# A change to a kernel

A Trainium2 kernel in raw Bass. Each change is traced through the code before it is run; then its result is given, and at the end why.

## The inputs

The reference program's inputs, by name, type and shape:

~~~text
L0_attn_x: float32 [4, 1024, 128]
L0_attn_Wqkv: float32 [128, 384]
L0_attn_Wo: float32 [128, 128]
L0_attn_conv_w: float32 [128, 7]
L0_ffn_gate_W: float32 [128, 8]
L0_ffn_W1: float32 [8, 128, 64]
L0_ffn_b1: float32 [8, 64]
L0_ffn_W2: float32 [8, 64, 128]
L0_ffn_b2: float32 [8, 128]
L0_ffn_Ws1: float32 [128, 64]
L0_ffn_bs1: float32 [64]
L0_ffn_Ws2: float32 [64, 128]
L0_ffn_bs2: float32 [128]
L0_ffn_route_scale: float32 []
~~~

## The kernel

This version passes the check below. Parts that the changes do not touch are left out, as marked.

~~~python
from contextlib import ExitStack
import numpy as np
import concourse.bass as bass
from concourse import mybir
F32 = mybir.dt.float32
BF16 = mybir.dt.bfloat16
ALU = mybir.AluOpType
ACT = mybir.ActivationFunctionType
AX_X = mybir.AxisListType.X
P = 128
HEADS = 8
HD = P // HEADS
# ... lines 13 to 15 left out
T = 1024
NT = T // P
HALF = 512
TPH = HALF // P
EPS = 1e-5
# ... lines 21 to 38 left out
FILL_FRONT = 5
FILL_X3, FILL_C4, FILL_LOGITS = 10, 4, 8
CH = 5
N_DMA = 16
# ... lines 43 to 47 left out
N_PRODUCTS = (4, 8, 11)
N_SOFTMAX_STEPS = 5
N_FIRST_STEPS = 4
N_SUMS, N_SIDE = 4, 2
N_FRONT = 3
# ... lines 53 to 58 stand in the diff
    return b * per_batch + n
def filled(b, use, half):
    return upto(b, N_PSA_FULL, PSA_AHEAD + 2 * use + half + 1)
def psF_bank(u, use):
    return upto(u, N_FRONT + N_HIDDEN, use) % 2
def freed(b, use, half):
    return upto(b, N_PSA_FREE, PSA_AHEAD + 2 * (use - (use > PSA_SCORES_T)) + half + 1)
class Chain:
    def __init__(self, sem, per_batch):
        self.sem, self.per_batch = sem, per_batch
    def start(self, eng, b):
        self.eng, self.b, self.n = eng, b, 0
    def __call__(self, ins):
        self.n += 1
        ins.then_inc(self.sem, 1)
        self.eng.wait_ge(self.sem, upto(self.b, self.per_batch, self.n))
    def done(self):
        assert self.n == self.per_batch, (self.n, self.per_batch)
def block_kernel(nc, x, Wqkv, Wo, conv_w, gate_W, W1, b1, W2, b2, Ws1, bs1, Ws2, bs2, route_scale, out):
    B = x.shape[0]
    x_tok = x.rearrange("b (j p) c -> b p j c", p=P)
    out_tok = out.rearrange("b (j p) c -> b p j c", p=P)
    with ExitStack() as ctx:
        def sb(name, shape, dt=F32):
            return ctx.enter_context(nc.sbuf_tensor(name, shape, dt))
        def psum(name, shape, dt=F32):
            return ctx.enter_context(nc.psum_tensor(name, shape, dt))
        def sem(name):
            return ctx.enter_context(nc.semaphore(name))
# ... lines 88 to 96 left out
        gate_sel = sb("gate_sel", [24, 4, P], BF16)
        table_load = sb("table_load", [P, 1])
        neg_half = sb("neg_half", [P, NT])
# ... lines 100 to 109 left out
        x_res = sb("x_res", [P, NT, P])
        xn = sb("xn", [P, NT, P])
        x2 = sb("x2", [P, NT, P])
        xn3 = sb("xn3", [P, NT, P])
# ... lines 114 to 116 left out
        mv = sb("mv", [P, NT, 2])
        neg_mean = sb("neg_mean", [P, 3, NT])
        var1, rstd1, nmr1 = sb("var1", [P, NT]), sb("rstd1", [P, NT]), sb("nmr1", [P, NT])
        ss2, var2, rstd2 = sb("ss2", [P, NT]), sb("var2", [P, NT]), sb("rstd2", [P, NT])
        ss3, var3, rstd3, nmr3 = sb("ss3", [P, NT]), sb("var3", [P, NT]), sb("rstd3", [P, NT]), sb("nmr3", [P, NT])
# ... lines 122 to 139 left out
        tapT = [sb(f"tapT{i}", [P, T]) for i in range(3)]
# ... lines 141 to 143 left out
        low_terms = space[:, n_terms:n_terms + T].rearrange("p (j c) -> p j c", c=P)
        hT = space[:, n_terms + T:n_terms + 2 * T]
        scoresT = space[:, 7 * T:8 * T]
        assert n_terms + 2 * T <= 8 * T
        x3T = sb("x3T", [P, T])
# ... lines 149 to 154 stand in the diff
        hid = sb("hid", [P, CH, T])
        y_out = sb("y_out", [P, NT, P])
        psA = psum("psA", [P, 2, HALF])
        psG = psum("psG", [P, 2, HALF])
        psH = psum("psH", [P, HALF])
        psY = psum("psY", [P, HALF])
        psF = psum("psF", [P, 2, HALF])
        wqkv_ld, conv_ld, wo_ld, ffn_ld = sem("wqkv_ld"), sem("conv_ld"), sem("wo_ld"), sem("ffn_ld")
        x_in_ld, x_res_ld, out_stored = sem("x_in_ld"), sem("x_res_ld"), [sem(f"out_stored{h}") for h in range(2)]
        pool_set, zeros_set, consts_ready = sem("pool_set"), sem("zeros_set"), sem("consts_ready")
        ident_ready = sem("ident_ready")
        w_zeroed, w_means, w_centred = sem("w_zeroed"), sem("w_means"), sem("w_centred")
        stats1 = sem("stats1")
        bn_done = sem("bn_done")
        first_step, first_var = sem("first_step"), sem("first_var")
        first_rstd, first_normed = sem("first_rstd"), sem("first_normed")
        ln1_ready, ln2_ready, ln3_ready, ln4_ready = sem("ln1_ready"), sem("ln2_ready"), sem("ln3_ready"), sem("ln4_ready")
        ln1_step, ln2_step, ln3_step, ln4_step = sem("ln1_step"), sem("ln2_step"), sem("ln3_step"), sem("ln4_step")
        xn_ready = sem("xn_ready")
        psA_full, psA_free, scores_read = sem("psA_full"), sem("psA_free"), sem("scores_read")
        k_feat, q_feat = sem("k_feat"), sem("q_feat")
        fk_ready, fq_ready = sem("fk_ready"), sem("fq_ready")
        kv_summed, kv_ready = sem("kv_summed"), sem("kv_ready")
        prod_ready, group_summed = sem("prod_ready"), sem("group_summed")
        logit_ready, prob_ready, softmax_step = sem("logit_ready"), sem("prob_ready"), sem("softmax_step")
        v_shifted, low_ready, low_used = sem("v_shifted"), sem("low_ready"), sem("low_used")
        terms_ready, terms_summed = sem("terms_ready"), sem("terms_summed")
        tap_scaled, sums_added, side_added = sem("tap_scaled"), sem("sums_added"), sem("side_added")
        first_ld, first_xn = [sem(f"first_ld{h}") for h in range(2)], [sem(f"first_xn{h}") for h in range(2)]
        first_turned, first_products, first_taps, first_added = sem("first_turned"), sem("first_products"), sem("first_taps"), sem("first_added")
        hT_ready, y_ready = sem("hT_ready"), sem("y_ready")
        ss2_ready, x2_ready, ss3_ready, xn3_ready = sem("ss2_ready"), sem("x2_ready"), sem("ss3_ready"), sem("xn3_ready")
        front_full, front_free = sem("front_full"), sem("front_free")
        hidden_full, hidden_free = sem("hidden_full"), sem("hidden_free")
# ... lines 189 to 196 stand in the diff
            return tile // TPH, bass.ts(tile % TPH, P)
        def first_bank(use, half):
            return {PSA_K: psA, PSA_Q: psF, PSA_V: psG, PSA_FK_TOK: psF}[use][:, half, :]
        def first_count(use, half):
            return 7 + half if use == PSA_V else 3 + 2 * half + (use == PSA_Q)
        def first_tap(tap):
            return (convT[0][:], tapT[0][:], tapT[1][:], tapT[2][:], gate_shared[:], x3T[:], hid[:, 0, :])[tap]
        def tap_home(b, tap):
            return (convT[b % 2], tapT[0], tapT[1], tapT[2], kexp, qexp, tapT[0])[tap][:]
        def product(eng, s, q, t0=0, t1=T):
            off = TERMS[SLOTS * q + s]
# ... lines 208 to 213 stand in the diff
            if u < 2 * B - 1:
                return psF[:, psF_bank(u, use), :]
            return psY[:] if use == C4 else psH[:]
        def last_chunk(u, c):
            return N_HIDDEN * (u - (2 * B - 2)) + c
        def hidden_bank(u, c):
            if u < 2 * B - 2:
                return psF[:, psF_bank(u, N_FRONT + c), :]
            return (psF[:, 0, :], psF[:, 1, :], psY[:], psA[:, 0, :])[LAST_BANKS[last_chunk(u, c)]]
        def attended(half):
            return psH[:] if half else psY[:]
        def outputs(u):
            if u < 2 * B - 3:
                return psG[:, 0, :] if u % 2 else psY[:]
            return psY[:] if u == 2 * B - 1 else psA[:, u % 2, :]
        def output_tile(u, n):
            return (psH if u == 2 * B - 1 and n >= TPH // 2 else outputs(u))[:, bass.ts(n, P)]
        def end_parts(u):
            return [range(0, TPH // 2), range(TPH // 2, TPH)] if u == 2 * B - 1 else [range(TPH)]
        def turned_gates(u):
            return (psG[0:24, 1, :] if u < 2 * B - 1 else psH[0:24, :]).bitcast(BF16)[:, 0:HALF]
        block = ctx.enter_context(nc.Block())
        @block.sync
        def _(sp):
            for half in range(2):
                tiles = slice(half * TPH, (half + 1) * TPH)
                sp.dma_start(x_in[:, tiles], x_tok[0][:, tiles]).then_inc(first_ld[half], 16)
# ... lines 241 to 243 left out
            sp.dma_start(x_res[:], x_tok[0]).then_inc(x_res_ld, 16)
# ... lines 245 to 264 left out
            def load_residual(b):
                sp.wait_ge(x2_ready, upto(b, NT, 0))
                sp.dma_start(x_res[:], x_tok[b]).then_inc(x_res_ld, 16)
# ... lines 268 to 275 left out
            def store(u):
                for part in end_parts(u):
                    sp.wait_ge(out_ready[u % 2], upto(u // 2, TPH, part[-1] + 1))
                    tiles = slice(u % 2 * TPH + part[0], u % 2 * TPH + part[-1] + 1)
                    sp.dma_start(out_tok[u // 2][:, tiles], y_out[:, tiles]).then_inc(out_stored[u % 2], 16)
# ... lines 281 to 292 left out
            for half in range(2):
                sp.wait_ge(out_stored[half], upto(B, N_DMA, half * N_DMA))
        N_FFN_LD = 16 * 12
        @block.gpsimd
        def _(pool):
# ... lines 298 to 323 left out
            def more_constants():
# ... lines 325 to 335 left out
                nc.gpsimd.memset(neg_half[0:1, 0:1], -0.5).then_inc(consts_ready, 1)
# ... lines 337 to 343 left out
            def first_conv(half):
                cols = bass.ts(half, HALF)
                for tap in range(1, TAPS):
# ... lines 347 to 349 left out
                    nc.gpsimd.tensor_tensor(convT[0][:, cols], convT[0][:, cols], first_tap(tap)[:, cols],
                                            ALU.add).then_inc(first_added, 1)
            def gate_constants():
# ... lines 353 to 358 left out
                nc.gpsimd.memset(neg_half[0:1, 0:1], -0.5).then_inc(consts_ready, 1)
            def rstd_of(var, src, scale, rstd, step, value, cols):
                nc.gpsimd.tensor_scalar(var[:, cols], src, scale, EPS, ALU.mult, ALU.add).then_inc(step, 1)
                pool.wait_ge(step, value)
                return nc.gpsimd.tensor_tensor(rstd[:, cols], var[:, cols], neg_half[:, cols], ALU.pow)
            def first_rstds():
                for half in range(2):
                    cols = slice(half * TPH, (half + 1) * TPH)
                    pool.wait_ge(first_var, half + 1)
                    nc.gpsimd.tensor_tensor(rstd1[:, cols], var1[:, cols], neg_half[:, cols],
                                            ALU.pow).then_inc(first_rstd, 1)
            def ln1(b):
# ... lines 371 to 374 left out
                rstd_of(var1, mv[:, :, 1], 1.0, rstd1, ln1_step, upto(b - 1, 2, 1), slice(0, NT)).then_inc(ln1_step, 1)
                pool.wait_ge(ln1_step, upto(b - 1, 2, 2))
                nc.gpsimd.tensor_tensor(nmr1[:], neg_mean[:, b % 3, :], rstd1[:], ALU.mult).then_inc(ln1_ready, 1)
            def add_tap(b, into, tap, added):
                nc.gpsimd.dma_start(tap_home(b, into), tap_home(b, tap), accum_op=ALU.add).then_inc(added, N_DMA)
# ... lines 380 to 383 left out
            def sum_taps_second(b):
                pool.wait_ge(tap_scaled, upto(b - 1, TAPS, 6))
                pool.wait_ge(sums_added, N_DMA * upto(b - 1, N_SUMS, 1))
                add_tap(b, 0, 4, sums_added)
                pool.wait_ge(side_added, N_DMA * upto(b - 1, N_SIDE, 1))
                add_tap(b, 2, 5, side_added)
            def sum_taps_third(b):
                pool.wait_ge(tap_scaled, upto(b - 1, TAPS, 7))
                pool.wait_ge(sums_added, N_DMA * upto(b - 1, N_SUMS, 2))
                add_tap(b, 0, 6, sums_added)
                pool.wait_ge(sums_added, N_DMA * upto(b - 1, N_SUMS, 3))
                pool.wait_ge(side_added, N_DMA * upto(b - 1, N_SIDE, 2))
                add_tap(b, 0, 2, sums_added)
            def ln2(u):
                pool.wait_ge(ss2_ready, u + 1)
                cols = slice(u % 2 * TPH, (u % 2 + 1) * TPH)
                rstd_of(var2, ss2[:, cols], 1.0 / P, rstd2, ln2_step, u + 1, cols).then_inc(ln2_ready, 1)
            def ln3(u):
                pool.wait_ge(ss3_ready, u + 1)
                cols = slice(u % 2 * TPH, (u % 2 + 1) * TPH)
                rstd_of(var3, ss3[:, cols], 1.0 / P, rstd3, ln3_step, upto(u, 2, 1), cols).then_inc(ln3_step, 1)
# ... lines 405 to 410 stand in the diff
                for i, part in enumerate(end_parts(u)):
                    pool.wait_ge(ss4_ready, u + 1 + i)
                    cols = slice(u % 2 * TPH + part[0], u % 2 * TPH + part[-1] + 1)
                    rstd_of(var4, ss4[:, cols], 1.0 / P, rstd4, ln4_step, u + 1 + i, cols).then_inc(ln4_ready, 1)
            def add_residual(u):
                tiles = slice(0, TPH)
                pool.wait_ge(out_scaled, u // 2 + 1)
                nc.gpsimd.tensor_tensor(y_out[:, tiles, :], y_out[:, tiles, :], x2[:, tiles, :],
                                        ALU.add).then_inc(out_ready[0], TPH)
# ... lines 420 to 424 left out
            for b in range(B + 1):
                attn, ffn, more = b < B, b >= 1, b < B - 1
                u0, u1 = 2 * b - 2, 2 * b - 1
                if ffn:
# ... lines 429 to 431 left out
                if attn and b:
                    sum_taps_second(b)
                if more:
                    ln1(b + 1)
                if ffn and attn:
                    ln3(u1)
                if attn and b:
                    sum_taps_third(b)
                if ffn and attn:
# ... lines 441 to 444 left out
                    first_conv(1)
                if attn:
                    ln2(2 * b)
                if more:
                    sum_taps_first(b + 1)
# ... lines 450 to 456 stand in the diff
        @block.scalar
        def _(act):
            def copy(dst, src):
                return nc.scalar.activation(dst, src, ACT.Copy)
            def evacuate(b, use, half, dst):
                act.wait_ge(psA_full, filled(b, use, half))
                copy(dst, psA[:, half, :]).then_inc(psA_free, 1)
            def normalise1(b, tiles=range(NT)):
                act.wait_ge(ln1_ready, upto(b - 1, 1, 1))
                act.wait_ge(psA_free, freed(b - 2, PSA_X, 1))
                for j in tiles:
                    nc.scalar.activation(xn[:, j, :], x_in[:, j, :], ACT.Identity, bias=nmr1[:, j:j + 1],
                                         scale=rstd1[:, j:j + 1]).then_inc(xn_ready, 1)
            def first_normalise():
                act.wait_ge(first_normed, 1)
                for j in range(TPH):
                    last = nc.scalar.activation(xn[:, j, :], x_in[:, j, :], ACT.Identity, bias=nmr1[:, j:j + 1],
                                                scale=rstd1[:, j:j + 1])
                last.then_inc(first_xn[0], 1)
# ... lines 476 to 478 left out
            def first_evacuations():
                for half in range(2):
                    first_evacuate(PSA_K, half, kT[:, PRE + half * HALF:PRE + (half + 1) * HALF])
                    first_evacuate(PSA_Q, half, qT[:, bass.ts(half, HALF)])
                for half in range(2):
                    first_evacuate(PSA_V, half, vT[:, VPRE + half * HALF:VPRE + (half + 1) * HALF])
# ... lines 485 to 492 left out
            def evacuate_x(b):
                if b >= 2:
                    act.wait_ge(y_ready, upto(b - 1, 2, 0))
# ... lines 496 to 506 left out
            def scale_taps(b, taps):
                for tap in taps:
# ... lines 509 to 518 left out
                    elif tap == 6:
                        act.wait_ge(sums_added, N_DMA * upto(b - 1, N_SUMS, 1))
                    nc.scalar.activation(tap_home(b, tap), vT[:, VPRE - tap:VPRE - tap + T], ACT.Copy,
                                         scale=cw[:, TAPS - 1 - tap:TAPS - tap]).then_inc(tap_scaled, 1)
            def key_parts(b):
                act.wait_ge(psA_free, freed(b - 1, PSA_Q, 1))
                if b >= 2:
                    act.wait_ge(sums_added, N_DMA * upto(b - 1, N_SUMS, 0))
# ... lines 527 to 551 left out
            def norm2(u):
                act.wait_ge(y_ready, u + 1)
                for n, j in enumerate(unit_tiles(u)):
                    last = nc.scalar.activation(squares[:, j, :], attended(u % 2)[:, bass.ts(n, P)], ACT.Square,
                                                accum_out=ss2[:, j:j + 1])
                last.then_inc(ss2_ready, 1)
            def norm3_squares(u):
                for n, j in enumerate(unit_tiles(u)):
                    act.wait_ge(x2_ready, upto(u, TPH, n + 1))
                    last = nc.scalar.activation(squares[:, j, :], x2_of(u)[:, j, :], ACT.Square,
                                                bias=neg_mean[:, u // 2 % 3, j:j + 1], accum_out=ss3[:, j:j + 1])
                last.then_inc(ss3_ready, 1)
            def normalise3(u):
                act.wait_ge(ln3_ready, u + 1)
                for j in unit_tiles(u):
                    last = nc.scalar.activation(xn3[:, j, :], x2_of(u)[:, j, :], ACT.Identity, bias=nmr3[:, j:j + 1],
                                                scale=rstd3[:, j:j + 1])
                last.then_inc(xn3_ready, 1)
# ... lines 570 to 580 left out
            def hidden(u, chunks):
                if u == 0:
                    act.wait_ge(ffn_ld, N_FFN_LD)
                for c in chunks:
                    act.wait_ge(hidden_full, upto(u, N_HIDDEN, c + 1))
                    nc.scalar.activation(hid[:, c, half_cols(u)], hidden_bank(u, c), ACT.Gelu,
                                         bias=b1c[:, c:c + 1]).then_inc(hidden_free, 1)
# ... lines 588 to 590 left out
            def gates_expert_major(u):
                act.wait_ge(gates_turned, u + 1)
                copy(gT[:, u % 2, :], turned_gates(u)).then_inc(gT_ready, 1)
            def gate_rows(u):
                act.wait_ge(gT_ready, u + 1)
                copy(hid[0:24, 4, half_cols(u)], gT[:, u % 2, :]).then_inc(shared_ready, 1)
            def norm4(u):
# ... lines 598 to 600 left out
                for i, part in enumerate(end_parts(u)):
                    act.wait_ge(experts_summed, u + 1 + i)
                    for n in part:
                        j = unit_tiles(u)[n]
                        last = nc.scalar.activation(kept[:, n, :], output_tile(u, n), ACT.Square,
                                                    accum_out=ss4[:, j:j + 1])
                    last.then_inc(ss4_ready, 1)
            def scale_outputs(u):
                if u >= 2:
                    act.wait_ge(out_stored[0], upto(u // 2, N_DMA, 0))
                act.wait_ge(ln4_ready, u + 1)
                for j in range(TPH):
                    last = nc.scalar.activation(y_out[:, j, :], outputs(u)[:, bass.ts(j, P)], ACT.Copy,
                                                scale=rstd4[:, j:j + 1])
                last.then_inc(out_scaled, 1)
# ... lines 616 to 622 left out
            for b in range(B + 1):
                attn, ffn, more = b < B, b >= 1, b < B - 1
                u0, u1 = 2 * b - 2, 2 * b - 1
                if attn:
# ... lines 627 to 642 left out
                    if ffn:
                        normalise3(u1)
                        hidden(u0, range(2, 4))
# ... lines 646 to 650 left out
                    if ffn:
# ... lines 652 to 654 left out
                    if more:
                        evacuate_x(b + 1)
                        evacuate_k(b + 1)
                    if ffn:
                        hidden(u1, range(0, 2))
                    if ffn:
                        norm4(u0)
                    if more:
                        evacuate_q(b + 1)
                    if ffn:
                        scale_outputs(u0)
                    if ffn:
                        hidden(u1, range(2, 4))
                        shared_hidden(u1)
                        gates_expert_major(u1)
                        gate_rows(u1)
                    if more:
                        key_parts(b + 1)
                        query_parts(b + 1)
                    norm2(2 * b)
# ... lines 675 to 682 stand in the diff
                    if more:
                        token_major_v(b + 1)
                        token_major_fk(b + 1)
                        norm3_squares(2 * b)
                        norm2(2 * b + 1)
                        scale_taps(b + 1, range(4, 5))
                        normalise3(2 * b)
                        if ffn:
# ... lines 691 to 704 stand in the diff
                    shared_hidden(u1)
                    gate_rows(u1)
                    norm4(u0 - 1)
                    norm4(u0)
                    norm4(u1)
        @block.vector
        def _(dve):
            nc.vector.memset(w1[:, 4 * P:5 * P], 0.0).then_inc(w_zeroed, 1)
            nc.vector.memset(w2[:, 4, :], 0.0).then_inc(w_zeroed, 1)
            nc.vector.memset(hid[0:32, 4, :], 1.0)
            nc.vector.memset(hid[32:HID, 4, :], 0.0)
            nc.vector.memset(ksum_sel[:], 0.0).then_inc(zeros_set, 1)
            def first_norm():
                first_chain.start(dve, 0)
                for half in range(2):
                    dve.wait_ge(first_ld[half], N_DMA)
                    tiles = range(half * TPH, (half + 1) * TPH)
                    cols = slice(half * TPH, (half + 1) * TPH)
                    for j in tiles:
                        last = nc.vector.bn_stats(bn[:, j, :], x_in[:, j, :])
                    first_chain(last)
                    for j in tiles:
                        last = nc.vector.bn_aggr(mv[:, j, :], bn[:, j, :])
                    first_chain(last)
                    nc.vector.tensor_scalar(var1[:, cols], mv[:, cols, 1], EPS, None, ALU.add).then_inc(first_var, 1)
                for half in range(2):
                    cols = slice(half * TPH, (half + 1) * TPH)
                    dve.wait_ge(first_rstd, half + 1)
                    nc.vector.scalar_tensor_tensor(out=nmr1[:, cols], in0=mv[:, cols, 0], scalar=-1.0,
                                                   in1=rstd1[:, cols], op0=ALU.mult,
                                                   op1=ALU.mult).then_inc(first_normed, 1)
                dve.wait_ge(first_normed, 2)
                for j in range(TPH, NT):
                    last = nc.vector.tensor_scalar(xn[:, j, :], x_in[:, j, :], rstd1[:, j:j + 1], nmr1[:, j:j + 1],
                                                   ALU.mult, ALU.add)
                last.then_inc(first_xn[1], 1)
                nc.vector.tensor_scalar(neg_mean[:, 0, :], mv[:, :, 0], -1.0, None, ALU.mult)
                for half in range(2):
                    dve.wait_ge(psA_full, filled(-1, PSA_X, half))
                    nc.vector.tensor_copy(xnT[0][:, bass.ts(half, HALF)], psA[:, half, :]).then_inc(first_turned, 1)
            def stats(b):
                dve.wait_ge(x_in_ld, upto(b, N_DMA, 0))
                for j in range(NT):
                    last = nc.vector.bn_stats(bn[:, j, :], x_in[:, j, :])
                last.then_inc(bn_done, 1)
                dve.wait_ge(bn_done, upto(b - 1, 1, 1))
                for j in range(NT):
                    last = nc.vector.bn_aggr(mv[:, j, :], bn[:, j, :])
                last.then_inc(stats1, 1)
            def centre_weights():
# ... lines 755 to 759 left out
                nc.vector.tensor_reduce(row_mean[:, 1:1 + CH], w2[:], AX_X, ALU.add).then_inc(w_means, 1)
                dve.wait_ge(w_means, 1)
                nc.vector.tensor_scalar(row_mean[:], row_mean[:], 1.0 / P, None, ALU.mult).then_inc(w_means, 1)
# ... lines 763 to 766 left out
            def key_features(b):
                dve.wait_ge(k_feat, upto(b, 1, 1))
                nc.vector.scalar_tensor_tensor(out=fkT[:], in0=kexp[:], scalar=1.0, in1=fkT[:], op0=ALU.min,
                                               op1=ALU.add, accum_out=ksum[:]).then_inc(fk_ready, 1)
            def query_features(b):
                dve.wait_ge(q_feat, upto(b, 1, 1))
                nc.vector.scalar_tensor_tensor(out=fqT[:], in0=qexp[:], scalar=1.0, in1=fqT[:], op0=ALU.min,
                                               op1=ALU.add).then_inc(fq_ready, 1)
            def products(b, s, beside=lambda n: None):
                if s == 0 and b:
                    dve.wait_ge(psA_free, freed(b - 1, PSA_Q, 1))
                if s == 1:
                    dve.wait_ge(y_ready, upto(b, 2, 0))
# ... lines 780 to 791 left out
            def linear_state(b, beside):
# ... lines 793 to 796 left out
                nc.vector.tensor_tensor(kv[:], psY[:, 0:P], head_mask[:], ALU.mult).then_inc(kv_ready, 1)
# ... lines 798 to 823 left out
            def weigh_low(b):
                dve.wait_ge(low_ready, upto(b, 1, 1))
                for half, src in enumerate((psH, psY)):
                    tiles = slice(half * TPH, (half + 1) * TPH)
# ... lines 828 to 832 left out
            def weigh(b, j, beside):
# ... lines 834 to 838 left out
                def term(m0, m1, src):
                    w = prob[:, j, m0:m1, :].unsqueeze(3).to_broadcast([P, m1 - m0, HEADS, HD])
                    dst = terms[:, j % TERM_BUFS, m0:m1, :].rearrange("p m (h d) -> p m h d", d=HD)
                    return nc.vector.tensor_tensor(dst, src.rearrange("p m (h d) -> p m h d", d=HD), w, ALU.mult)
# ... lines 843 to 852 left out
            def add_conv(b, half):
                dve.wait_ge(terms_summed, upto(b, NT, TPH * (half + 1)))
                if b:
                    dve.wait_ge(sums_added, N_DMA * upto(b - 1, N_SUMS, N_SUMS))
                else:
                    dve.wait_ge(first_added, (TAPS - 1) * (half + 1))
                cols = bass.ts(half, HALF)
                nc.vector.tensor_tensor(hT[:, cols], psH[:], convT[b % 2][:, cols], ALU.add).then_inc(hT_ready, 1)
            def residual(u, beside=lambda n: None):
                b, half = u // 2, u % 2
                dve.wait_ge(x_res_ld, upto(b, N_DMA, 16))
                dve.wait_ge(ln2_ready, u + 1)
                if 0 < b < B - 1:
                    dve.wait_ge(out_ready[half], upto(b, TPH, 0))
                for j in range(half * TPH, (half + 1) * TPH):
                    nc.vector.scalar_tensor_tensor(out=x2_of(u)[:, j, :], in0=attended(half)[:, bass.ts(j % TPH, P)],
# ... lines 869 to 874 stand in the diff
                m1, c1, m2, c2, msum, mrec = (t[:] for t in gmax)
                tt, ts, red = nc.vector.tensor_tensor, nc.vector.tensor_scalar, nc.vector.tensor_reduce
                rec, copy = nc.vector.reciprocal, nc.vector.tensor_copy
                def spread(t):
                    return t.unsqueeze(2).to_broadcast(bc)
                for n in steps:
# ... lines 881 to 884 left out
                    if n == 0:
                        ins = ts(den_, gexp[:], 1.0, None, ALU.add)
                    elif n == 1:
                        ins = rec(sig, den_)
                    elif n == 2:
                        ins = ts(score, sig, rscale[:], None, ALU.mult)
                    elif n == 3:
                        ins = red(m1, score, AX_X, ALU.max)
                    elif n == 4:
                        ins = tt(eq, score, spread(m1), ALU.is_equal)
                    elif n == 5:
                        ins = tt(cand, eq, first_pref[:], ALU.mult)
                    elif n == 6:
                        ins = red(c1, cand, AX_X, ALU.max)
                    elif n == 7:
                        ins = tt(one1, cand, spread(c1), ALU.is_equal)
                    elif n == 8:
                        ins = nc.vector.scalar_tensor_tensor(out=rest, in0=one1, scalar=-BIG, in1=score,
                                                             op0=ALU.mult, op1=ALU.add)
                    elif n == 9:
# ... lines 905 to 911 left out
                    elif n == 13:
                        ins = tt(one2, cand, spread(c2), ALU.is_equal)
                    elif n == 14:
                        ins = tt(both, one1, one2, ALU.add)
                    elif n == 15:
                        ins = tt(both, both, score, ALU.mult)
                    elif n == 16:
                        ins = tt(msum, m1, m2, ALU.add)
                    elif n == 17:
                        ins = rec(mrec, msum)
                    elif n == 18:
                        ins = tt(g, both, spread(mrec), ALU.mult)
                    elif n == 19:
# ... lines 925 to 927 left out
                    elif n == 20:
                        ins = tt(rest, g, gparts[:, :, 0, :], ALU.subtract)
                    elif n == 21:
                        ins = copy(gparts[:, :, 1, :], rest)
                    elif n == 22:
                        ins = tt(cand, rest, gparts[:, :, 1, :], ALU.subtract)
                    else:
                        ins = copy(gparts[:, :, 2, :], cand)
                    ins.then_inc(gate_step, 1)
            def gate_hidden(u, chunks):
                cols = bass.ts(u % 2, HALF)
                for c in chunks:
# ... lines 940 to 946 stand in the diff
                    dve.wait_ge(out_stored[u % 2], upto(u // 2, N_DMA, 0))
                for i, part in enumerate(end_parts(u)):
                    dve.wait_ge(ln4_ready, u + 1 + i)
                    for n in part:
                        j = u % 2 * TPH + n
                        nc.vector.scalar_tensor_tensor(out=y_out[:, j, :], in0=output_tile(u, n), scalar=rstd4[:, j:j + 1],
                                                       in1=x2_of(u)[:, j, :], op0=ALU.mult,
                                                       op1=ALU.add).then_inc(out_ready[u % 2], 1)
# ... lines 955 to 957 left out
            for b in range(B + 1):
                attn, ffn, more = b < B, b >= 1, b < B - 1
                u0, u1 = 2 * b - 2, 2 * b - 1
                if attn:
# ... lines 962 to 966 left out
                    if more and b:
# ... lines 968 to 970 left out
                def gate_step_of(u, first):
                    def beside(n):
                        if attn and ffn:
                            gates(u, (first + n,))
                    return beside
                if attn and not more:
# ... lines 977 to 984 stand in the diff
                    linear_state(b, gate_step_of(u0, 3 if more else 0))
                    if b == 0:
                        stats(b + 1)
                        centre_weights()
                        dve.wait_ge(consts_ready, 2)
                    if ffn:
                        gates(u0, range(5 if more else 2, 24))
                    softmax_logits(b)
                    if ffn:
                        gate_hidden(u0, range(0, 4))
                    softmax_weights(b)
                    weigh_low(b)
                    for j in range(NT):
# ... lines 998 to 1010 stand in the diff
                else:
                    gates(u0, range(0, 24))
                    done = 0
                    for c, step in enumerate(LAST_GATE_STEPS):
# ... lines 1015 to 1023 left out
        def _(pe):
            def claim_psA(b, use, half):
# ... lines 1026 to 1028 left out
                elif use == PSA_SCORES and b == 0:
                    pe.wait_ge(psA_free, freed(b, PSA_V_TOK, half))
                elif use == PSA_V_TOK:
# ... lines 1032 to 1034 left out
            def turn(b, use, src):
                for j in range(NT):
                    h, cols = bank(j)
# ... lines 1038 to 1079 left out
            def linear_state(b, first):
                if not first:
                    pe.wait_ge(x2_ready, upto(b, NT, -TPH))
# ... lines 1083 to 1086 left out
            def sum_heads(b, s):
# ... lines 1088 to 1093 left out
                for half in range(2):
                    if s == 0:
                        claim_psA(b, PSA_SCORES, half)
                    cols = bass.ts(half, HALF)
# ... lines 1098 to 1112 left out
            def low(b):
                pe.wait_ge(kv_ready, b + 1)
                if b:
                    pe.wait_ge(x2_ready, upto(b, NT, 0))
# ... lines 1117 to 1120 left out
            def sum_terms(b, j):
# ... lines 1122 to 1124 left out
                elif j == TPH:
                    pe.wait_ge(hT_ready, upto(b, 2, 1))
                dst = psH[:, bass.ts(j % TPH, P)]
# ... lines 1128 to 1133 left out
            def output(b, half):
# ... lines 1135 to 1137 left out
                for j in range(TPH * half, TPH * (half + 1)):
                    dst = attended(half)[:, bass.ts(j % TPH, P)]
                    pe.matmul(dst, hT[:, bass.ts(j, P)], wo[:], start=True, stop=False)
                    ins = pe.matmul(dst, xnT[b % 2][:, bass.ts(j, P)], ident[:], is_transpose=True, start=False, stop=True)
                ins.then_inc(y_ready, 1)
            def unit_tiles(u):
                return range(u % 2 * TPH, (u % 2 + 1) * TPH)
            def half_cols(u):
                return bass.ts(u % 2, HALF)
            def turn_x3(u):
                if u == 2 * B - 1:
                    pe.wait_ge(front_free, upto(u, N_FRONT, 0))
                elif u:
# ... lines 1151 to 1157 stand in the diff
            def gate_logits(u):
                if 0 < u < 2 * B - 1:
                    pe.wait_ge(hidden_free, upto(u, N_HIDDEN, 0))
                if u < 2 * B - 2 and u % 2:
                    keep_busy(FILL_C4, front(u, C4))
                pe.wait_ge(front_free, upto(u, N_FRONT, 1))
                pe.matmul(front(u, C4), w1[:, 4 * P:5 * P], x3T[:, half_cols(u)], start=True, stop=True).then_inc(front_full, 1)
            def turn_logits(u):
                if u < 2 * B - 2 and u % 2:
                    keep_busy(FILL_LOGITS, front(u, LOGITS))
                pe.wait_ge(front_free, upto(u, N_FRONT, 2))
                for n, j in enumerate(unit_tiles(u)):
                    ins = pe.transpose(front(u, LOGITS)[:, bass.ts(n, EXPERTS)], gate_shared[0:EXPERTS, bass.ts(j, P)],
                                       ident[0:EXPERTS, 0:EXPERTS])
                ins.then_inc(front_full, 1)
            def hidden(u, chunks):
                for c in chunks:
                    k = last_chunk(u, c)
                    if k in (2, 3):
                        pe.wait_ge(front_free, upto(u + 1, N_FRONT, 2))
                    elif k > 3:
                        before = max(i for i in range(k) if LAST_BANKS[i] == LAST_BANKS[k])
                        pe.wait_ge(hidden_free, upto(2 * B - 2, N_HIDDEN, before + 1))
                    elif k >= 0:
                        pe.wait_ge(front_free, upto(u, N_FRONT, N_FRONT - k))
                    elif c >= 2:
                        pe.wait_ge(hidden_free, upto(u, N_HIDDEN, c - 1))
                    else:
                        pe.wait_ge(front_free, upto(u, N_FRONT, c + 2))
                    pe.matmul(hidden_bank(u, c), w1[:, bass.ts(c, P)], x3T[:, half_cols(u)],
                              start=True, stop=True).then_inc(hidden_full, 1)
            def gates_expert_major(u):
# ... lines 1190 to 1193 left out
                for n in range(TPH):
                    ins = pe.transpose(dst[:, bass.ts(n, P)], gparts[:, n].rearrange("p a e -> p (a e)"), identb[:])
                ins.then_inc(gates_turned, 1)
            def spread_gates(u, chunks):
                for c in chunks:
                    if c == 0 and u == 0:
                        pe.wait_ge(consts_ready, 3)
                    if c == 0 and u % 2 == 0 and 0 < u < 2 * B - 2:
# ... lines 1202 to 1210 stand in the diff
                elif u % 2 == 0:
                    pe.wait_ge(low_used, u // 2 + 2)
                pe.wait_ge(hidden_free, upto(u, N_HIDDEN, 4))
                pe.wait_ge(shared_ready, upto(u, 2, 2))
                for n in tiles:
                    j = u % 2 * TPH + n
                    for c in (CH - 1, *range(CH - 1)):
                        if n == tiles[0] and c < CH - 1:
                            pe.wait_ge(gated, upto(u, 4, c + 1))
                        ins = pe.matmul(output_tile(u, n), hid[:, c, bass.ts(j, P)], w2[:, c, :],
                                        start=(c == CH - 1), stop=(c == CH - 2))
                    if n in [part[-1] for part in end_parts(u)]:
                        ins.then_inc(experts_summed, 1)
            def keep_busy(n, bank=psH):
                for k in range(n):
                    pe.transpose(bank[:, bass.ts(k % TPH, P)], ident[:], ident[:])
            pe.wait_ge(ident_ready, 1)
            keep_busy(WARM_UP, psG[:, 0, :])
# ... lines 1229 to 1231 left out
            for b in range(B + 1):
                attn, ffn, more = b < B, b >= 1, b < B - 1
                u0, u1 = 2 * b - 2, 2 * b - 1
                if attn:
# ... lines 1236 to 1267 left out
                    if ffn:
                        spread_gates(u0, range(0, 2))
                        gate_logits(u1)
                        spread_gates(u0, range(2, 4))
                        turn_logits(u1)
                    if more:
                        project_k(b + 1)
                    if ffn:
                        hidden(u1, range(0, 2))
                    if b == 0:
                        project_q(b + 1)
                    if ffn:
                        experts_out(u0)
                    if b == 0:
                        keep_busy(FIRST_FILL_TERMS, psG[:, 1, :])
                    for j in range(NT):
                        if ffn:
                            if j == 2:
                                hidden(u1, range(2, 4))
                            if j == 4:
                                gates_expert_major(u1)
                            if j in (5, 6):
                                spread_gates(u1, range(2 * (j - 5), 2 * (j - 4)))
                        if more:
# ... lines 1292 to 1294 left out
                                project_v(b + 1)
                        sum_terms(b, j)
                        if j == TPH:
                            output(b, 0)
                    output(b, 1)
# ... lines 1300 to 1319 stand in the diff
                    spread_gates(u0, range(0, 2))
                    hidden(u1, (0,))
                    spread_gates(u0, (2,))
# ... lines 1323 to 1336 stand in the diff
def kernel(**inputs):
    import concourse.bacc as bacc
    from concourse.bass_utils import run_bass_kernel_spmd
    nc = bacc.Bacc("TRN2", target_bir_lowering=False, num_devices=1)
    arrays, args = {}, []
# ... lines 1342 to 1352 left out
~~~

## The check

Each version is built for the chip and then run in the instruction-level simulator with its race detector on. The run must end, and the outputs must be finite and agree with the reference within bounds. A version can fail by a data race, a semaphore race, a deadlock, NaN or inf, wrong values, a read of memory that it has not written, or a refusal by the build. The simulator fills memory that was never written with NaN and refuses most reads of bytes that still belong to an earlier tile.

## Change 1, to the kernel above

~~~diff
--- before.py
+++ after.py
@@ -53,6 +53,7 @@
 N_HIDDEN = 4
 X3, C4, LOGITS = range(N_FRONT)
 N_GATE_STEPS = 24
+N_LAST_STEPS = 4
 LAST_BANKS = (0, 1, 2, 3, 0, 1, 2, 0)
 LAST_GATE_STEPS = (12, 15, 18, 21)
 def upto(b, per_batch, n):
@@ -149,6 +150,7 @@
         gate_shared = sb("gate_shared", [P, T])
         gexp = sb("gexp", [P, TPH, EXPERTS])
         gtmp = [sb(f"gtmp{i}", [P, TPH, EXPERTS]) for i in range(10)]
+        cross = sb("cross", [P, TPH])
         gmax = [sb(f"gmax{i}", [P, TPH]) for i in range(6)]
         gparts = sb("gparts", [P, TPH, 3, EXPERTS], BF16)
         gT = sb("gT", [24, 2, HALF], BF16)
@@ -189,8 +191,10 @@
         gates_turned, shared_ready = sem("gates_turned"), sem("shared_ready")
         gate_spread, gated = sem("gate_spread"), sem("gated")
         gate_step, gT_ready, experts_summed = sem("gate_step"), sem("gT_ready"), sem("experts_summed")
+        last_step, last_var, last_rstd, last_xn3 = sem("last_step"), sem("last_var"), sem("last_rstd"), sem("last_xn3")
         ss4_ready, out_scaled = sem("ss4_ready"), sem("out_scaled")
         out_ready = [sem(f"out_ready{h}") for h in range(2)]
+        last_chain = Chain(last_step, N_LAST_STEPS)
         softmax_chain = Chain(softmax_step, N_SOFTMAX_STEPS)
         first_chain = Chain(first_step, N_FIRST_STEPS)
         def bank(tile):
@@ -208,6 +212,8 @@
             t0 = max(t0, HALF if off == 512 else 0)
             return eng.tensor_tensor(prods[:, QUADS * (s % 2) + q, t0:t1], qT[:, t0:t1],
                                      kT[:, PRE - off + t0:PRE - off + t1], ALU.mult)
+        def spread_bank(u, c):
+            return psF[:, 3 - c, :] if u == 2 * B - 1 and c >= 2 else psG[:, c % 2, :]
         def x2_of(u):
             return x2[:] if u < 2 * B - 2 else qexp[:].rearrange("p (j c) -> p j c", c=P)
         def front(u, use):
@@ -405,6 +411,10 @@
                 pool.wait_ge(ln3_step, upto(u, 2, 2))
                 nc.gpsimd.tensor_tensor(nmr3[:, cols], neg_mean[:, u // 2 % 3, cols], rstd3[:, cols],
                                         ALU.mult).then_inc(ln3_ready, 1)
+            def last_ln3():
+                pool.wait_ge(last_var, 1)
+                nc.gpsimd.tensor_tensor(rstd3[:, TPH:NT], var3[:, TPH:NT], neg_half[:, TPH:NT],
+                                        ALU.pow).then_inc(last_rstd, 1)
             def ln4(u):
                 if u == 2 * B - 1:
                     pool.wait_ge(out_ready[1], upto(B - 1, TPH, 0))
@@ -450,7 +460,7 @@
                 if attn:
                     ln3(2 * b)
                 if not attn:
-                    ln3(u1)
+                    last_ln3()
                     ln4(u0 - 1)
                     ln4(u0)
                     ln4(u1)
@@ -675,8 +685,8 @@
                     if not more:
                         norm3_squares(2 * b)
                         nc.scalar.activation(table_load[:], neg_half[:, 0:1], ACT.Exp)
+                        normalise3(2 * b)
                         norm2(2 * b + 1)
-                        normalise3(2 * b)
                     if more:
                         evacuate_v(b + 1)
                         scale_taps(b + 1, range(0, 4))
@@ -691,14 +701,13 @@
                             norm4(u1)
                 else:
                     evacuate_x3(u0)
-                    norm3_squares(u1)
                     gate_logits(u0)
-                    normalise3(u1)
                     evacuate_x3(u1)
                     gate_logits(u1)
                     shared_hidden(u0)
+                    hidden(u0, range(0, 2))
                     gates_expert_major(u0)
-                    hidden(u0, range(0, 4))
+                    hidden(u0, range(2, 4))
                     gate_rows(u0)
                     hidden(u1, range(0, 4))
                     gates_expert_major(u1)
@@ -869,6 +878,32 @@
                                                    scalar=rstd2[:, j:j + 1],
                                                    in1=x_res[:, j, :], op0=ALU.mult, op1=ALU.add).then_inc(x2_ready, 1)
                     beside(j % TPH)
+            def last_variance():
+                u, tiles = 2 * B - 1, slice(TPH, NT)
+                scratch = tapT[0][:, 0:HALF].rearrange("p (j c) -> p j c", c=P)
+                dve.wait_ge(y_ready, u + 1)
+                dve.wait_ge(x_res_ld, upto(u // 2, N_DMA, N_DMA))
+                last_chain.start(dve, 0)
+                for n, j in enumerate(range(TPH, NT)):
+                    ins = nc.vector.scalar_tensor_tensor(out=scratch[:, n, :], in0=attended(1)[:, bass.ts(n, P)], scalar=2.0 / P,
+                                                         in1=x_res[:, j, :], op0=ALU.mult, op1=ALU.mult,
+                                                         accum_out=cross[:, n:n + 1])
+                last_chain(ins)
+                dve.wait_ge(ln2_ready, u + 1)
+                last_chain(nc.vector.scalar_tensor_tensor(out=var3[:, tiles], in0=ss2[:, tiles], scalar=1.0 / P,
+                                                          in1=rstd2[:, tiles], op0=ALU.mult, op1=ALU.mult))
+                last_chain(nc.vector.tensor_tensor(var3[:, tiles], var3[:, tiles], cross[:], ALU.add))
+                last_chain(nc.vector.tensor_tensor(var3[:, tiles], var3[:, tiles], rstd2[:, tiles], ALU.mult))
+                nc.vector.scalar_tensor_tensor(out=var3[:, tiles], in0=var3[:, tiles], scalar=EPS,
+                                               in1=mv[:, tiles, 1], op0=ALU.add, op1=ALU.add).then_inc(last_var, 1)
+            def last_normalise():
+                u = 2 * B - 1
+                dve.wait_ge(last_rstd, 1)
+                dve.wait_ge(x2_ready, upto(u, TPH, TPH))
+                for j in range(TPH, NT):
+                    last = nc.vector.tensor_scalar(xn3[:, j, :], x2_of(u)[:, j, :], neg_mean[:, u // 2 % 3, j:j + 1],
+                                                   rstd3[:, j:j + 1], ALU.add, ALU.mult)
+                last.then_inc(last_xn3, 1)
             def gates(u, steps):
                 bc = [P, TPH, EXPERTS]
                 den_, sig, score, eq, cand, one1, rest, one2, both, g = (t[:] for t in gtmp)
@@ -940,7 +975,7 @@
                     dve.wait_ge(gate_spread, upto(u, 4, c + 1))
                     if u >= 2 * B - 2:
                         dve.wait_ge(hidden_free, upto(u, N_HIDDEN, c + 1))
-                    nc.vector.tensor_tensor(hid[:, c, cols], hid[:, c, cols], psG[:, c % 2, :],
+                    nc.vector.tensor_tensor(hid[:, c, cols], hid[:, c, cols], spread_bank(u, c),
                                             ALU.mult).then_inc(gated, 1)
             def finish(u):
                 if u >= 2:
@@ -977,8 +1012,12 @@
                     products(b, 2)
                 if attn and b >= 2:
                     finish(u0 - 1)
+                if not attn:
+                    last_variance()
                 if ffn:
                     residual(u1)
+                if not attn:
+                    last_normalise()
                 if more:
                     products(b, 2, gate_step_of(u0, 0))
                 if attn:
@@ -998,13 +1037,16 @@
                         def two_gate_steps(n):
                             if ffn and j < TPH:
                                 gates(u1, range(2 * (3 * j + n), 2 * (3 * j + n + 1)))
+                        if j == NT - 1 and not more:
+                            residual(2 * b)
                         weigh(b, j, two_gate_steps)
                         if ffn:
                             if j in (5, 7):
                                 gate_hidden(u1, range(j - 5, j - 3))
                         if j == TPH:
                             add_conv(b, 0)
-                    residual(2 * b)
+                    if more:
+                        residual(2 * b)
                     add_conv(b, 1)
                     if more:
                         key_features(b + 1)
@@ -1151,7 +1193,10 @@
                     pe.wait_ge(hidden_free, upto(u, N_HIDDEN, -1))
                 if 0 < u < 2 * B - 2 and u % 2 == 0:
                     keep_busy(FILL_X3, front(u, X3))
-                pe.wait_ge(xn3_ready, u + 1)
+                if u == 2 * B - 1:
+                    pe.wait_ge(last_xn3, 1)
+                else:
+                    pe.wait_ge(xn3_ready, u + 1)
                 for n, j in enumerate(unit_tiles(u)):
                     ins = pe.transpose(front(u, X3)[:, bass.ts(n, P)], xn3[:, j, :], ident[:])
                 ins.then_inc(front_full, 1)
@@ -1202,9 +1247,11 @@
                         pe.wait_ge(out_ready[1], upto(u // 2, TPH, 0))
                     if c < 2:
                         pe.wait_ge(gT_ready, u + 1)
-                    if c >= 2 or u == 2 * B - 1:
+                    if u == 2 * B - 1 and c >= 2:
+                        pe.wait_ge(hidden_free, upto(u, N_HIDDEN, 2 * c - 2))
+                    elif c >= 2 or u == 2 * B - 1:
                         pe.wait_ge(gated, upto(u, 4, c - 1))
-                    pe.matmul(psG[:, c % 2, :], gate_sel[:, c, :], gT[:, u % 2, :], start=True, stop=True).then_inc(gate_spread, 1)
+                    pe.matmul(spread_bank(u, c), gate_sel[:, c, :], gT[:, u % 2, :], start=True, stop=True).then_inc(gate_spread, 1)
             def experts_out(u, tiles=range(TPH)):
                 if u >= 2 * B - 3:
                     pe.wait_ge(scores_read, 2 * B)
@@ -1300,20 +1347,21 @@
                     if more:
                         token_major_v(b + 1)
                         token_major_fk(b + 1)
-                    if ffn:
-                        experts_out(u1, range(TPH if more else TPH - 1))
+                    if ffn and more:
+                        experts_out(u1)
                 else:
                     spare = psA[:, 0, :]
                     turn_x3(u0)
-                    experts_out(u0 - 1, range(TPH - 1, TPH))
+                    experts_out(u0 - 1, range(0, 1))
                     gate_logits(u0)
-                    keep_busy(FILL_FRONT, spare)
+                    experts_out(u0 - 1, range(1, 2))
                     turn_logits(u0)
+                    experts_out(u0 - 1, range(2, 3))
                     hidden(u0, range(0, 2))
                     turn_x3(u1)
                     keep_busy(FILL_FRONT, spare)
                     gate_logits(u1)
-                    keep_busy(FILL_FRONT, spare)
+                    experts_out(u0 - 1, range(3, TPH))
                     turn_logits(u1)
                     hidden(u0, range(2, 4))
                     gates_expert_major(u0)
@@ -1323,14 +1371,11 @@
                     hidden(u1, (1,))
                     spread_gates(u0, (3,))
                     hidden(u1, range(2, 4))
+                    experts_out(u0, (0,))
                     gates_expert_major(u1)
-                    experts_out(u0, (0,))
-                    spread_gates(u1, range(0, 2))
                     experts_out(u0, (1,))
-                    spread_gates(u1, (2,))
-                    experts_out(u0, (2,))
-                    spread_gates(u1, (3,))
-                    experts_out(u0, (3,))
+                    spread_gates(u1, range(0, 4))
+                    experts_out(u0, range(2, TPH))
                     experts_out(u1)
 _INS = ['L0_attn_x', 'L0_attn_Wqkv', 'L0_attn_Wo', 'L0_attn_conv_w', 'L0_ffn_gate_W', 'L0_ffn_W1', 'L0_ffn_b1',
         'L0_ffn_W2', 'L0_ffn_b2', 'L0_ffn_Ws1', 'L0_ffn_bs1', 'L0_ffn_Ws2', 'L0_ffn_bs2', 'L0_ffn_route_scale']
~~~

### Trace

1. The diff in order.
- N_LAST_STEPS = 4 and `cross` [P, TPH], 16 bytes per partition, are added.
- Semaphores last_step, last_var, last_rstd and last_xn3 are added, with `last_chain`.
- `spread_bank` moves chunks 2 and 3 of unit 2B-1 to psF banks 1 and 0.
- Pool runs `last_ln3` in place of `ln3(u1)`.
- ACT moves `normalise3(2*b)` ahead of `norm2(2*b+1)`, drops `norm3_squares(u1)` and `normalise3(u1)`, and splits `hidden(u0)`.
- DVE gains `last_variance` and `last_normalise`, and in the last batch `residual(2*b)` moves before `weigh` of j=7.
- PE `turn_x3(2B-1)` waits on last_xn3. spread_gates waits on hidden_free for the moved banks. All of `experts_out(2B-3)` goes to the tail, and the u0/u1 output order changes.

2. Chain count. `last_chain(ins)` runs once after the tile loop, then three times more, so n = 4. The waits are upto(0,4,n) = 1, 2, 3, 4. The fifth instruction increments last_var. Each var3 read-after-write on VectorE therefore has a semaphore wait, which the Trainium skill (VectorE: DVE Perf Modes) requires. The `cross` values of the first three tiles are covered by the increment of the fourth.

3. Is the formula right? With x2 = a·rstd2 + x and a of zero mean over channels, the variance is rstd2²·Σa²/P + rstd2·(2/P)Σa·x + var(x). The code forms (ss2/P)·rstd2, adds cross, multiplies by rstd2, then adds EPS and mv[...,1]. These agree. The replaced code already centred x2 with neg_mean of x, so it also assumed that a has zero mean. mv still belongs to batch B-1, because `stats(b + 1)` last ran for b+1 = B-1. `last_normalise` computes (x2 + neg_mean)·rstd3, which equals the old Identity form. One assumption remains: accum_out with op1=mult must sum, while the only printed VectorE precedent has op1=add. The Trainium skill does not say which applies.

4. Who else uses the scratch, tapT[0][:, 0:512]? Its last reader is the accumulating DMA `add_tap(b, 0, 6, sums_added)`. `add_conv` waited for sums_added of all N_SUMS, so that DMA has landed. x_res has `dve.wait_ge(x_res_ld, upto(u // 2, N_DMA, N_DMA))`. ss2 is written by ACT, which increments ss2_ready. Pool waits for that and increments ln2_ready, and the second chain step waits on ln2_ready.

5. PSUM access in `last_variance`: attended(1) is psH. DVE reads it after y_ready ≥ 2B. ACT `norm2(2B-1)` reads the same psH after `act.wait_ge(y_ready, u + 1)`, the same value. Nothing orders these reads before ln2_ready, so they can overlap. The Trainium skill (PSUM — Partial Sum Buffer) counts read against read on one bank and quadrant as a collision on silicon. Neither access writes, so no value depends on their order. Whether the simulator's detector reports two reads is not shown by the printed code. This stays open as the main risk. Later PE writes of psH (X3 of u1) wait for last_xn3, which follows every DVE read there, and ACT's through ln2_ready.

6. The last_* loop. DVE last_var → Pool last_rstd → DVE last_normalise, which also waits x2_ready ≥ upto(2B-1, 4, 4) = 8B, reached by `residual(u1)` just before. Pool's `last_ln3` stands before ln4, and ln2(u1) should precede it in lines 429-431, which are left out. `residual(u1)` needed the same ln2_ready before. For tiles 4..7, the older readers of xn3 (PE turn of 2B-3), rstd3 (ACT) and var3 (Pool) finished before DVE's gates of 2B-3, through front_full and the ACT evacuation.

7. Removed increments: ss3_ready, ln3_ready and xn3_ready lose their final unit. The visible waiters for that unit were ln3(u1), normalise3(u1) and turn_x3(u1), all replaced. No printed final wait uses the old counts.

8. Does early `residual(2*b)` deadlock? DVE at j=7 waits ln2_ready for 2B-2. This needs y_ready from PE `output(b, 0)`, issued after sum_terms at j=4. That output needs hT_ready from `add_conv(b, 0)`, which DVE runs at j=4. Before norm2, ACT needs the turned gates of u1, which PE supplies at j=4 from gate steps that end at j=3. PE at j=6 needs gated chunk 0, supplied by DVE at j=5. No cycle appears. x2_of is qexp here, and tap 5's side DMA read of it finished before the last sum that `add_conv` awaited.

9. ACT swap: `normalise3(2*b)` needs Pool ln3(2b), which follows norm3_squares(2b) and not norm2(2b+1). It completes without the swapped instruction.

10. `experts_out(2B-3)` in the tail reads hid columns 512..1023. ACT rewrites chunks 0..3 of them in `hidden(u1)` after hidden_full, incremented by PE matmuls issued after all four tiles. Matmuls complete in program order, so that wait covers the reads. hid chunk 4 is rewritten later still. `shared_hidden(u0)` should touch only the other half. Output goes to psA bank 1, while filler and hidden chunk k=3 use bank 0. The increment comes at n=3 only, once.

11. Spread banks. For u1, LAST_BANKS gives chunks 0..3 psF0, psF1, psY, psF0. Spread c=2 writes psF1 after hidden_free +2, when chunk 1 has been read. Spread c=3 writes psF0 after +4, when chunk 3 has been read. psG banks 0 and 1 wait gated 4u-1 and 4u, which are u0's chunks 2 and 3. DVE reads by the same function and waits gate_spread per chunk. Index 3-c is 1 or 0, within psF.

12. Tail cycle check. PE hidden(u0,0..1) waits front_free of u0. turn_x3(u1) waits DVE, which needs nothing later from PE. hidden(u0,2..3) wait front_free of u1 +2, given by ACT gate_logits(u1). ACT then reads chunks 0..1, already issued. Then come gates turned, chunks 2..3 and hidden(u1), with k=7 waiting on hidden_free of k=4. `experts_out(u0,(0,))` before gates_expert_major(u1) waits gated of u0, whose four spreads are already issued. DVE's interleaving in lines 1015-1023 is left out, though unchanged. No cycle is found.

13. Legality: VectorE takes one PSUM input (psH) with x_res from SBUF. Pool's pow touches SBUF only. PSUM totals 8 banks.

14. Weighing. Orders, counts and banks close. The riskiest access is DVE's psH read beside ACT's norm2. Both are reads after y_ready, and `pe.wait_ge(last_xn3, 1)` protects them from the next write. A detector that treats two reads as a bank conflict would make this B. A smaller risk is the accumulation rule of step 3. A pass is the more likely forecast.

Verdict before the run: it passes the check (chance of passing: 66 in 100).

### Result

The version failed with a data race.

~~~text
PsumBankConflict: PSUM bank conflict (core 0): DVE READ(psH) and the earlier Activation READ(psH) both use PSUM bank 4, partitions 0-31, and nothing orders them: the earlier instruction is Activation instruction #311 and engine DVE is only synchronized with Activation instructions through #298.
Prior Instruction I-1023 : ACT Activation out=[dt.float32@squares_set+896:[[1024, 128], [1, 128]], dt.float32@ss2_set+7:[[8, 128], [1, 1]]] in=[dt.float32@psH_set+384:[[512, 128], [1, 128]], 0, 1, 0] func=ActivationFunctionType.Square  update:S[ss2_ready]++1
Current Instruction I-1904 : DVE TensorScalarPtr wait:S[x_res_ld]>=64 out=[dt.float32@tapT0_set:[[1024, 128], [1, 128]], dt.float32@cross_set:[[4, 128], [1, 1]]] in=[dt.float32@psH_set:[[512, 128], [1, 128]], 0.015625, dt.float32@x_res_set+512:[[1024, 128], [1, 128]]] op0=AluOpType.mult reverse0=False op1=AluOpType.mult reverse1=False apply_transpose=False is_tensor_scalar_addr=False is_scalar_tensor_tensor=True is_tensor_tensor_scan=False negate_second_output=False 
~~~

## Why change 1 failed

Another version passed the same check. Against the failing version:

~~~diff
--- before.py
+++ after.py
@@ -881,7 +881,7 @@
             def last_variance():
                 u, tiles = 2 * B - 1, slice(TPH, NT)
                 scratch = tapT[0][:, 0:HALF].rearrange("p (j c) -> p j c", c=P)
-                dve.wait_ge(y_ready, u + 1)
+                dve.wait_ge(ss2_ready, u + 1)
                 dve.wait_ge(x_res_ld, upto(u // 2, N_DMA, N_DMA))
                 last_chain.start(dve, 0)
                 for n, j in enumerate(range(TPH, NT)):
~~~

`output(b, 1)` increments y_ready once psH is filled. ACT's `norm2(2B-1)` starts on `act.wait_ge(y_ready, u + 1)`, and `last_variance` starts on the same count, `dve.wait_ge(y_ready, u + 1)`. Both then read `attended(1)`, which is psH. The prior instruction is ACT's fourth Square: psH offset 384, into ss2 column 7, carrying the ss2_ready increment. The current one is DVE's first cross product, at psH offset 0. Its x_res_ld wait for 64 gives B = 4. DVE is synchronized with ACT only through #298, and the Square is #311. The `ln2_ready` wait comes only after all four DVE reads, too late.

The deciding rule stands in the message and in the Trainium skill's PSUM page: two engines must not access one bank and quadrant together, two reads included, whatever the columns.

`dve.wait_ge(ss2_ready, u + 1)` waits for the increment on ACT's last Square, and ACT's queue is strict FIFO, so all four squares precede the DVE reads. This cures the conflict. The old `residual(u1)` read psH only after `ln2_ready`, which Pool issues after ss2_ready.

A chip would be harmed whenever the reads overlap: the PSUM page measured errors and mostly wrong data for ScalarE-read against VectorE-read. This kernel was not run on a chip.

The trace in hindsight. Step 5 found the exact pair and saw that nothing orders it, and cited the page that counts read against read as a collision. It then wrote "Neither access writes, so no value depends on their order", which is false on the chip: the same page says colliding readers mostly get wrong data. It also left open whether the detector reports two reads; the result shows that it does, and counts them as a data race. Step 14 turned this open point into a forecast of a pass, at 66. The printed lines were enough: both engines wait for the same y_ready count, and the only wait that includes ACT's squares, `dve.wait_ge(ln2_ready, u + 1)`, follows the reads.

Step 3's doubt, whether accum_out sums when op1 is mult, did not materialise: the passing version keeps those lines and its values agree in the simulator. The trace named no other fault, and its remaining orders and counts hold on recount.

To carry over. When a change makes VectorE read a PSUM tile that ScalarE also reads, check that one engine waits, directly or through another engine's increment, for the other's last read; a shared wait on the producer does not keep two readers out of one bank and quadrant.
